# A change to a kernel

A Trainium2 kernel in raw Bass. Each change is traced through the code before it is run; then its result is given, and at the end why.

## The inputs

From the reference program:

~~~python
kernel_name = 'mk_xattn_seq_d4_seqx_r2_4c1af9'
~~~

The reference program's inputs, by name, type and shape:

~~~text
x: float32 [8, 512, 512]
ctx_2048: float32 [8, 512, 1024]
mask_S_fk1: float32 [512]
mask_S_fk0: float32 [512]
L0_xattn_Wq: float32 [512, 1024]
L0_xattn_Wk: float32 [1024, 1024]
L0_xattn_Wv: float32 [1024, 1024]
L0_xattn_Wo: float32 [1024, 512]
L0_xattn_bo: float32 [512]
L0_xattn_token_indices_A: int32 [2]
L0_xattn_token_indices_B: int32 [2]
L1_xattn_wq: float32 [512, 512]
L1_xattn_wk: float32 [1024, 128]
L1_xattn_wv: float32 [1024, 128]
L1_xattn_wo: float32 [512, 512]
L1_xattn_norm_w: float32 [512]
L2_xattn_wq: float32 [512, 512]
L2_xattn_wk: float32 [1024, 128]
L2_xattn_wv: float32 [1024, 128]
L2_xattn_wo: float32 [512, 512]
L2_xattn_norm_w: float32 [512]
L3_xattn_wq: float32 [512, 512]
L3_xattn_wk: float32 [1024, 128]
L3_xattn_wv: float32 [1024, 128]
L3_xattn_wo: float32 [512, 512]
L3_xattn_norm_w: float32 [512]
~~~

## The kernel

This version passes the check below. Parts that the changes do not touch are left out, as marked.

~~~python
from contextlib import ExitStack
import concourse.bass as bass
from concourse import mybir
P = 128
W = 512
F32 = mybir.dt.float32
F32R = mybir.dt.float32r
I32 = mybir.dt.int32
ALU = mybir.AluOpType
ACT = mybir.ActivationFunctionType
AX = mybir.AxisListType
B = 8
C = 512
CT = 1024
S = 512
INNER0 = 1024
INNER = 512
KV = 128
LAYERS = 3
PROJ = INNER0 + LAYERS * KV
KT = S // P
QT = S // P
CK = C // P
EPS = 1e-5
SUPPRESS = 20.0
DMA = 16
SHIFT = 96
BIAS = 64
def as_f32(ap):
    return ap.bitcast(F32)
def project_context(nc, name, ctx_t, weights, scratch, is_k):
    KC = CT // P
    VP = 3
    WB = PROJ // P if is_k else KT * VP
    NCH = KC // 2
    CHUNK_AT = {2 * j + 1: j for j in range(NCH)}
    with ExitStack() as mem:
        def sb(n, shape, dt):
            return mem.enter_context(nc.sbuf_tensor(f"{name}_{n}", shape, dt))
        def sem(n):
            return mem.enter_context(nc.semaphore(f"{name}_{n}"))
# ... lines 42 to 47 left out
        ps = mem.enter_context(nc.psum_tensor(f"{name}_ps", [P, 2, W], F32))
# ... lines 49 to 54 left out
        stored = [sem(f"stored{i}") for i in range(2)]
        w_rows = weights.rearrange("(k p) n -> p k n", p=P)
        taken = out_lo if is_k else out_hi
        def chunk_view(j):
            return raw[:, j % 2, 0:2 * S].rearrange("p (k s) -> p k s", k=2)
        def width(n):
            return W if is_k or n % VP < 2 else LAYERS * KV
        def raw_count(b, j):
            return b * (DMA * NCH // 2) + DMA * (KC // 2 + j // 2 + 1)
        block = mem.enter_context(nc.Block())
        @block.gpsimd
        def _(pool):
            for credit in (taken, *stored):
                pool.sem_inc(credit, 1)
        @block.sync
        def _(sp):
            def load(b, place, j):
                sp.wait_ge(lo_done, place * NCH + KC + j - 1)
                src = ctx_t[b].rearrange("(k p) s -> p k s", p=P)
                sp.dma_start(chunk_view(j), src[:, 2 * j:2 * j + 2, :]).then_inc(raw_in[j % 2], DMA)
            for k in range(KC):
                if k >= 2:
                    sp.wait_ge(lo_done, k - 1)
                sp.dma_start(raw[:, k % 2, :], w_rows[:, k, :]).then_inc(raw_in[k % 2], DMA)
            for j in range(NCH):
                load(0, 0, j)
            with sp.Fori(0, B // 2) as bb:
                for par in range(2):
                    b = bb * 2 + par
                    for n in range(WB):
                        m = par * WB + n
                        sp.wait_ge(taken, 1 + b * WB + n + 1)
                        if is_k:
                            dst = scratch[b, n].rearrange("c p s -> p c s")
                        else:
                            dst = scratch[b, n // VP][:, (n % VP) * W:(n % VP) * W + width(n)]\
                                .rearrange("p (c s) -> p c s", c=1)
                        src = out[m % 2][:, :, 0:width(n)]
                        sp.dma_start(dst, as_f32(src) if is_k else src).then_inc(stored[m % 2], DMA)
                        if n in CHUNK_AT:
                            load((b + 1) % B, b + 1, CHUNK_AT[n])
            for i in range(2):
                sp.wait_ge(stored[i], 1 + DMA * WB * B // 2)
        @block.scalar
        def _(act):
            def round_chunk(place, par, j):
                act.wait_ge(raw_in[j % 2], raw_count(place, j))
                act.activation(c_hi[par][:, 2 * j:2 * j + 2, :], chunk_view(j), ACT.Copy).then_inc(hi_done, 1)
            for k in range(KC):
                act.wait_ge(raw_in[k % 2], DMA * (k // 2 + 1))
                act.activation(w_hi[:, k, :], raw[:, k % 2, :], ACT.Copy).then_inc(hi_done, 1)
            for j in range(NCH):
                round_chunk(0, 0, j)
            with act.Fori(0, B // 2) as bb:
                for par in range(2):
                    b = bb * 2 + par
                    for n in range(WB):
                        m = par * WB + n
                        w = width(n)
                        act.wait_ge(block_done, b * WB + n + 1)
                        act.wait_ge(stored[m % 2], 1 + bb * (DMA * WB) + DMA * (m // 2))
                        act.activation(out[m % 2][:, 0, 0:w], ps[:, m % 2, 0:w], ACT.Copy).then_inc(out_hi, 1)
                        if n in CHUNK_AT:
                            round_chunk(b + 1, 1 - par, CHUNK_AT[n])
        @block.vector
        def _(dve):
            def rest_chunk(place, par, j):
                dve.wait_ge(hi_done, place * NCH + KC + j + 1)
                dve.tensor_tensor(c_lo[par][:, 2 * j:2 * j + 2, :], chunk_view(j),
                                  as_f32(c_hi[par][:, 2 * j:2 * j + 2, :]), ALU.subtract).then_inc(lo_done, 1)
            for k in range(KC):
                dve.wait_ge(hi_done, k + 1)
                dve.tensor_tensor(w_lo[:, k, :], raw[:, k % 2, :], as_f32(w_hi[:, k, :]), ALU.subtract)\
                    .then_inc(lo_done, 1)
            for j in range(NCH):
                rest_chunk(0, 0, j)
            with dve.Fori(0, B // 2) as bb:
                for par in range(2):
                    b = bb * 2 + par
                    for n in range(WB):
                        m = par * WB + n
                        if is_k:
                            dve.wait_ge(out_hi, b * WB + n + 1)
                            dve.tensor_tensor(out[m % 2][:, 1, :], ps[:, m % 2, :], as_f32(out[m % 2][:, 0, :]),
                                              ALU.subtract).then_inc(out_lo, 1)
                        if n in CHUNK_AT:
                            rest_chunk(b + 1, 1 - par, CHUNK_AT[n])
        @block.tensor
        def _(pe):
            with pe.Fori(0, B // 2) as bb:
                for par in range(2):
                    b = bb * 2 + par
                    pe.wait_ge(lo_done, (b + 1) * NCH + KC)
                    for n in range(WB):
                        m = par * WB + n
                        if par == 0 and n < 2:
                            pe.wait_ge(taken, 1 + b * WB)
                        else:
                            pe.wait_ge(taken, 1 + b * WB + n - 1)
                        for k in range(KC):
                            if is_k:
                                pairs = [(w, c[par][:, k, :]) for w, c in ((w_hi, c_hi), (w_hi, c_lo), (w_lo, c_hi))]
                                pairs = [(w[:, k, n * P:(n + 1) * P], c) for w, c in pairs]
                            else:
                                t, c0 = n // VP, (n % VP) * W
                                pairs = [(c[par][:, k, t * P:(t + 1) * P], w[:, k, c0:c0 + width(n)])
                                         for c, w in ((c_hi, w_hi), (c_hi, w_lo), (c_lo, w_hi))]
                            for i, (stationary, moving) in enumerate(pairs):
                                last = pe.matmul(ps[:, m % 2, 0:width(n)], stationary, moving,
                                                 start=(k == 0 and i == 0), stop=(k == KC - 1 and i == 2))
                        last.then_inc(block_done, 1)
class Kind:
    def __init__(self, layers, inner, head, shared_kv):
        self.layers = layers
        self.d = head
        self.T = inner // P
        self.H = P // head
        self.shared = shared_kv
        self.PASS = 4 * head // P
        self.NS = self.H // 2 * KT
        self.M = self.H * QT
        self.KHEADS = 1 if shared_kv else self.H
        assert self.M == 2 * self.NS and self.T % RING == 0
RING = 4
AHEAD = 3
def attention_layers(nc, name, kind, x_in, x_out, k_scratch, v_scratch, wq, wo, norm_w=None, bias=None):
    L, d, T, H, NS, M, PASS = kind.layers, kind.d, kind.T, kind.H, kind.NS, kind.M, kind.PASS
    N = L * B
    has_norm = norm_w is not None
    scale = d ** -0.5
    UT = T // RING
    PV = 2 * KT
    SPLIT_AT = T - AHEAD
    RS = 4 if kind.shared else 1
    XT = CK if has_norm else CK // 2
    XC = CK // XT
    with ExitStack() as mem:
        def sb(n, shape, dt):
            return mem.enter_context(nc.sbuf_tensor(f"{name}_{n}", shape, dt))
        def sem(n):
            return mem.enter_context(nc.semaphore(f"{name}_{n}"))
        wq_hi = sb("wq_hi", [P, CK, T * P], F32R)
        wq_lo = sb("wq_lo", [P, CK, T * P], F32R)
# ... lines 198 to 202 left out
        x_res = sb("x_res", [P, RS, S], F32) if has_norm else x_raw[:, 1:2, :]
# ... lines 204 to 206 left out
        a_lo = sb("a_lo", [P, T, S], F32R)
        q_ops = sb("q_ops", [P, RING, H, PASS, S], F32R)
        k_ops = sb("k_ops", [P, RING, kind.KHEADS, PASS, S], F32R)
        v = sb("v", [P, KT, P], F32)
        probs = sb("probs", [P, NS, 2, S], F32)
        stage = sb("stage", [P, 2, S], F32)
        max_cols = sb("max_cols", [P, P + QT], F32)
        ident = sb("ident", [P, P], F32)
        ones = sb("ones", [P, P if has_norm else d], F32)
        if has_norm:
            w_raw = sb("w_raw", [P, 1, 4 * W], F32)
            qf = sb("qf", [P, S], F32)
            inv = sb("inv", [P, S], F32)
            sq = sb("sq", [P, 2, S], F32)
            ms = sb("ms", [P, 2, S], F32)
            nw = sb("nw", [P, CK], F32)
        else:
# ... lines 224 to 228 left out
            key_no, key_no_i = spare[0:1, 6, :], spare[0:1, 7, :].bitcast(I32)
            b_hi, b_lo = brow.bitcast(F32R), stage[0:2, 0, :].bitcast(F32R)
            ind = [stage[0:1, 1, :].bitcast(F32R), hit[:, 3, :].bitcast(F32R)]
            tok_i = v[0:1, 0, 0:4].bitcast(I32)
            tok, tok_w = v[0:1, 0, 4:8], v[0:1, 0, 8:12]
        ps = mem.enter_context(nc.psum_tensor(f"{name}_ps", [P, 8, W], F32))
        MAXB, OUTB, DENB = (4, 5), 6, 7
        TURNB, QB, SUMB = 4, 5, 5
        OB = (4, 5, 4, 5)
        consts = sem("consts")
        consts_v = sem("consts_v")
        rows_in = sem("rows_in")
        brow_step = sem("brow_step")
        bias_rows = sem("bias_rows")
        rows_set = sem("rows_set")
        w_in = [sem(f"w_in{i}") for i in range(2)]
        nw_in = sem("nw_in")
        w_rounded = sem("w_rounded")
        w_split = sem("w_split")
        x_in_s = sem("x_in")
        x_hi_done = sem("x_hi_done")
        x_split = sem("x_split")
        sq_step = sem("sq_step")
        ssum_done = sem("ssum_done")
        ms_step = sem("ms_step")
# ... lines 254 to 258 left out
        q_in = [sem(f"q_in{i}") for i in range(RING)]
        k_in = [sem(f"k_in{i}") for i in range(RING)]
        v_in = sem("v_in")
        smax = sem("smax")
        reduced = sem("reduced")
# ... lines 264 to 266 left out
        exped = sem("exped")
        pv = sem("pv")
        recip_done = sem("recip_done")
        normed = sem("normed")
        o_hi = sem("o_hi")
        o_lo = sem("o_lo")
        o_proj = sem("o_proj")
        res_in = [sem(f"res_in{i}") for i in range(RS)]
        added = sem("added")
        stored = [sem(f"stored{i}") for i in range(2)]
        def bank(i):
            return ps[:, i, :]
        def k_head(h):
            return 0 if kind.shared else h
        def rows(p):
            return SHIFT if p == PASS - 1 else P
        def place(it, t):
            return (it + 1, t - T) if t >= T else (it, t)
        def ring_count(it, t):
            return it * UT + t // RING + 1
        WCH = 2 * T * P * CK // (4 * W)
        HALF = WCH // 2
        def chunk(w, c):
            src = w.rearrange("(k p) n -> p k n", p=P)
            n = src.shape[1] // HALF
            return src[:, (c % HALF) * n:(c % HALF + 1) * n, :]
        def raw_chunk(c, slot):
            n = (CK if c < HALF else T) // HALF
            return w_raw[:, slot, :].rearrange("p (k n) -> p k n", k=n), range((c % HALF) * n, (c % HALF + 1) * n)
# ... lines 296 to 298 left out
        def _(sp):
            def load_k(it, t, n=None):
                s = t % RING
                b, l = (0, 0) if n is None else (n % B, n // B)
                for i, part in enumerate((0, 1, 0)):
                    at = (i * d) % P
                    dst = as_f32(k_ops[at:at + d, s, :, (i * d) // P, :])
                    if kind.shared:
                        src = k_scratch[b, INNER0 // P + l, part][t * d:(t + 1) * d, :]
                        src = src.rearrange("(h p) s -> p h s", h=1)
                    else:
                        src = k_scratch[b, t, part].rearrange("(h p) s -> p h s", h=H)
                    sp.dma_start(dst, src).then_inc(k_in[s], DMA)
            def load_q(it, t):
                s = t % RING
                sp.wait_ge(q_lo, it * T + t + 1)
                for h in range(H):
                    for i, part in enumerate((qn_hi, qn_hi, qn_lo)):
                        at = (i * d) % P
                        sp.dma_start(as_f32(q_ops[at:at + d, s, h, (i * d) // P, :]),
                                     as_f32(part[h * d:(h + 1) * d, :])).then_inc(q_in[s], DMA)
            def load_v(t, n=None):
                b, l = (0, 0) if n is None else (n % B, n // B)
                src = v_scratch[b].rearrange("k p n -> p k n")
                if kind.shared:
                    sp.dma_start(v[:, :, :], src[:, :, bass.ds(INNER0 + l * KV, KV)]).then_inc(v_in, DMA)
                else:
                    sp.dma_start(v[:, :, :], src[:, :, t * P:(t + 1) * P]).then_inc(v_in, DMA)
            def load_x(b, c):
                src = x_in[b].rearrange("(k p) s -> p k s", p=P)[:, c * XT:(c + 1) * XT, :]
                sp.dma_start(x_raw[:, :, :], src).then_inc(x_in_s, DMA)
            load_x(0, 0)
            if has_norm:
                sp.dma_start(nw[:, :], norm_w[0]).then_inc(nw_in, DMA)
                sp.dma_start(w_raw[:, 0, :].rearrange("p (k n) -> p k n", k=CK), chunk(wq[0], 0)).then_inc(w_in[0], DMA)
            else:
                sp.dma_start(bo_cols[:, :], bias["bo"]).then_inc(rows_in, DMA)
# ... lines 336 to 351 left out
                for c in range(WCH):
                    if c >= 2:
                        sp.wait_ge(w_split, c - 1)
                    if 2 <= c <= XC:
                        sp.wait_ge(x_split, c - 1)
                        load_x(0, c - 1)
                    dst, ks = raw_chunk(c, c % 2)
                    sp.dma_start(dst, chunk((wq if c < HALF else wo)[0], c)).then_inc(w_in[c % 2], DMA)
            for t in range(AHEAD):
                load_k(0, t)
# ... lines 362 to 364 left out
            with sp.Fori(0, N) as it:
                nxt = (it + 1) % N
                for t in range(T):
                    sp.wait_ge(scored, 1 + (it * T + t) * NS)
                    it_q, t_q = place(it, t + AHEAD)
                    load_k(it_q, t_q, it if t + AHEAD < T else nxt)
                    if t == 0:
                        sp.wait_ge(x_split, (it + 1) * XC)
                        for i in range(2):
                            sp.wait_ge(stored[i], 1 + it * (2 * DMA))
                        load_x(nxt % B, 0)
                        if has_norm:
                            with sp.If(it % B == 0):
                                dst = w_raw[:, 0, :].rearrange("p (k n) -> p k n", k=T)
                                sp.wait_ge(w_split, 2 * (it // B) + 1)
                                sp.dma_start(dst, chunk(wo[it // B], 1)).then_inc(w_in[0], DMA)
                    if t == SPLIT_AT:
                        for c in range(1, XC):
                            sp.wait_ge(x_split, (it + 1) * XC + c)
                            load_x(nxt % B, c)
                    if t == SPLIT_AT and has_norm:
                        with sp.If(it % B == B - 1):
                            sp.wait_ge(w_split, 2 * (it // B) + 2)
                            sp.dma_start(w_raw[:, 0, :].rearrange("p (k n) -> p k n", k=CK),
                                         chunk(wq[nxt // B], 0)).then_inc(w_in[0], DMA)
                            sp.dma_start(nw[:, :], norm_w[nxt // B]).then_inc(nw_in, DMA)
                    if t == T - 1:
                        src = x_in[it % B]
                        sp.wait_ge(added, 1 + it * CK)
                        if not has_norm:
                            sp.wait_ge(x_split, (it + 2) * XC)
                        for o in range(RS):
                            sp.dma_start(x_res[:, o, :], src[o * P:(o + 1) * P, :]).then_inc(res_in[o], DMA)
                    if not kind.shared:
                        sp.wait_ge(pv, 1 + (it * T + t + 1) * PV)
                        load_v((t + 1) % T, it if t + 1 < T else nxt)
                    load_q(it_q, t_q)
                if kind.shared:
                    sp.wait_ge(pv, 1 + (it + 1) * (T * PV))
                    load_v(0, nxt)
                for o in range(CK):
                    sp.wait_ge(added, 1 + it * CK + o + 1)
                    sp.dma_start(x_out[it % B][o * P:(o + 1) * P, :], stage[:, o % 2, :]).then_inc(stored[o % 2], DMA)
                    if o + RS < CK:
                        sp.dma_start(x_res[:, (o + RS) % RS, :],
                                     x_in[it % B][(o + RS) * P:(o + RS + 1) * P, :])\
                            .then_inc(res_in[(o + RS) % RS], DMA)
            for i in range(2):
                sp.wait_ge(stored[i], 1 + N * CK // 2 * DMA)
            sp.wait_ge(x_in_s, (N + 1) * XC * DMA)
        @block.gpsimd
        def _(pool):
            for credit in (scored, pv, added, normed, *stored):
                pool.sem_inc(credit, 1)
            pool.memset(ident[:, :], 0.0).then_inc(consts, 1)
            pool.wait_ge(consts, 1)
            pool.affine_select(out=ident[:, :], in_=ident[:, :], compare_op=ALU.not_equal, fill=1.0, base=0,
                               pattern=[[-1, P]], channel_multiplier=1).then_inc(consts, 1)
            if not has_norm:
                pool.iota(key_no_i, pattern=[[1, S]], base=0, channel_multiplier=0).then_inc(consts, 1)
            SQ = 2 * CK - 2
            def split_x(n):
                for c in range(XC):
                    pool.wait_ge(x_hi_done, n * XC + c + 1)
                    for k in range(XT):
                        last = pool.tensor_tensor(x_lo[:, c * XT + k, :], x_raw[:, k, :],
                                                  as_f32(x_hi[:, c * XT + k, :]), ALU.subtract)
                    if not has_norm:
                        last.then_inc(x_split, 1)
                if not has_norm:
                    return
                first = n * SQ
                pool.tensor_tensor(sq[:, 0, :], x_raw[:, 0, :], x_raw[:, 0, :], ALU.mult).then_inc(sq_step, 1)
                for k in range(1, CK):
                    pool.tensor_tensor(sq[:, 1, :], x_raw[:, k, :], x_raw[:, k, :], ALU.mult).then_inc(sq_step, 1)
                    pool.wait_ge(sq_step, first + 2 * k)
                    ins = pool.tensor_tensor(sq[:, 0, :], sq[:, 0, :], sq[:, 1, :], ALU.add)
                    ins.then_inc(x_split if k == CK - 1 else sq_step, 1)
                    if k < CK - 1:
                        pool.wait_ge(sq_step, first + 2 * k + 1)
            def rest_q(it, t):
                if has_norm:
                    pool.wait_ge(q_hi, it * T + t + 1)
                    pool.tensor_tensor(qn_lo[:, :], qf[:, :], as_f32(qn_hi[:, :]), ALU.subtract).then_inc(q_lo, 1)
            def rest_output(it, t):
                pool.wait_ge(o_hi, it * T + t + 1)
                pool.tensor_tensor(a_lo[:, t, :], stage[:, t % 2, :], as_f32(a_hi[:, t, :]), ALU.subtract)\
                    .then_inc(o_lo, 1)
            split_x(0)
            for t in range(AHEAD):
                rest_q(0, t)
            with pool.Fori(0, N) as it:
                for t in range(T):
                    if t > 0:
                        rest_output(it, t - 1)
                    if t == SPLIT_AT:
                        split_x(it + 1)
                    if t == T - 1:
                        rest_output(it, t)
                    rest_q(*place(it, t + AHEAD))
        @block.scalar
        def _(act):
            def round_chunk(c, slot, count, l=0):
                act.wait_ge(w_in[slot], count * DMA)
                raw, ks = raw_chunk(c, slot)
                if c < HALF and has_norm:
                    act.wait_ge(nw_in, (l + 1) * DMA)
                for i, k in enumerate(ks):
                    if c < HALF and has_norm:
                        ins = act.activation(wq_hi[:, k, :], raw[:, i, :], ACT.Copy, scale=nw[:, k:k + 1])
                    else:
                        ins = act.activation((wq_hi if c < HALF else wo_hi)[:, k, :], raw[:, i, :], ACT.Copy)
                ins.then_inc(w_rounded, 1)
            def round_x(n, c):
                act.wait_ge(x_in_s, (n * XC + c + 1) * DMA)
                act.activation(x_hi[:, c * XT:(c + 1) * XT, :], x_raw[:, :, :], ACT.Copy).then_inc(x_hi_done, 1)
            def inv_rms(n):
                act.wait_ge(ms_step, 2 * (n + 1))
                act.activation(inv[:, :], ms[:, 1, :], ACT.Sqrt, scale=scale * scale).then_inc(inv_done, 1)
            def round_q(it, t, first=False):
                if has_norm:
                    act.wait_ge(q_taken, it * T + t + 1)
                else:
                    act.wait_ge(q_proj, it * T + t + 1)
                if not first:
                    it_p, t_p = (it, t - 1) if t > 0 else (it - 1, T - 1)
                    act.wait_ge(q_in[t_p % RING], ring_count(it_p, t_p) * (3 * H * DMA))
                if has_norm:
                    act.activation(qn_hi[:, :], qf[:, :], ACT.Copy).then_inc(q_hi, 1)
                else:
                    act.activation(qn_hi[:, :], bank(QB), ACT.Copy, scale=scale).then_inc(q_hi, 1)
            def shift(it, t):
                act.wait_ge(turned, it * T + t + 1)
                for h in range(H):
                    ins = act.activation(q_ops[SHIFT:SHIFT + 1, t % RING, h, PASS - 1, :],
                                         ps[32 * h:32 * h + 1, TURNB, :], ACT.Copy)
                ins.then_inc(shifted, 1)
            def round_output(it, t):
                act.wait_ge(normed, 1 + it * T + t + 1)
                act.activation(a_hi[:, t, :], stage[:, t % 2, :], ACT.Copy).then_inc(o_hi, 1)
            if has_norm:
                round_x(0, 0)
# ... lines 507 to 516 left out
            with act.Fori(0, N) as it:
                for t in range(T):
                    for s in range(NS):
                        act.wait_ge(scored, 1 + (it * T + t) * NS + s + 1)
                        act.activation(probs[:, s], ps[:, 2 * (s % 2):2 * (s % 2) + 2, :], ACT.Exp)\
                            .then_inc(exped, 1)
                        if t == SPLIT_AT and s % 2 == 1 and s // 2 < XC:
                            round_x(it + 1, s // 2)
                        if t > 0 and s == NS // 2:
                            round_output(it, t - 1)
                        if has_norm and t == 0 and s == NS // 2:
                            with act.If(it % B == 0):
                                round_chunk(1, 0, 2 * (it // B) + 2)
                        if has_norm and t == SPLIT_AT and s == NS // 2:
                            with act.If(it % B == B - 1):
                                round_chunk(0, 0, 2 * (it // B) + 3, it // B + 1)
                    shift(*place(it, t + 1))
                    if has_norm and t == SPLIT_AT:
                        inv_rms(it + 1)
                    if t == T - 1:
                        round_output(it, t)
                    round_q(*place(it, t + AHEAD))
        @block.vector
        def _(dve):
            dve.memset(max_cols[:, :], 0.0).then_inc(consts_v, 1)
            dve.memset(ones[:, :], 1.0).then_inc(consts_v, 1)
            dve.memset(as_f32(q_ops[X0:P, :, :, PASS - 1, :]), 0.0).then_inc(consts_v, 1)
            dve.memset(as_f32(k_ops[X0:P, :, :, PASS - 1, :]), 0.0).then_inc(consts_v, 1)
            dve.wait_ge(consts_v, 4)
            dve.memset(as_f32(k_ops[SHIFT:SHIFT + 1, :, :, PASS - 1, :]), 1.0).then_inc(consts_v, 1)
            if not has_norm:
                dve.wait_ge(rows_in, 5 * DMA)
                dve.wait_ge(consts, 3)
                step = [0]
                def then(ins):
                    step[0] += 1
                    ins.then_inc(brow_step, 1)
                    dve.wait_ge(brow_step, step[0])
                then(dve.tensor_scalar(brow, mrow, -1.0, 1.0, ALU.mult, ALU.add))
# ... lines 556 to 570 left out
            def rest_chunk(c, slot, count):
                dve.wait_ge(w_rounded, count)
                raw, ks = raw_chunk(c, slot)
                hi, lo = (wq_hi, wq_lo) if c < HALF else (wo_hi, wo_lo)
                for i, k in enumerate(ks):
                    if c < HALF and has_norm:
                        ins = dve.scalar_tensor_tensor(out=lo[:, k, :], in0=raw[:, i, :], scalar=nw[:, k:k + 1],
                                                       in1=as_f32(hi[:, k, :]), op0=ALU.mult, op1=ALU.subtract)
                    else:
                        ins = dve.tensor_tensor(lo[:, k, :], raw[:, i, :], as_f32(hi[:, k, :]), ALU.subtract)
                ins.then_inc(w_split, 1)
            def mean_square(n):
                dve.wait_ge(ssum_done, n + 1)
                dve.tensor_scalar(ms[:, 0, :], bank(SUMB), 1.0 / C, EPS, ALU.mult, ALU.add).then_inc(ms_step, 1)
                dve.wait_ge(ms_step, 2 * n + 1)
                dve.reciprocal(ms[:, 1, :], ms[:, 0, :]).then_inc(ms_step, 1)
            def take_q(it, t, first=False):
                if has_norm:
                    dve.wait_ge(q_proj, it * T + t + 1)
                    if not first:
                        dve.wait_ge(q_lo, it * T + t)
                    dve.wait_ge(inv_done, it + 1)
                    dve.tensor_tensor(qf[:, :], bank(QB), inv[:, :], ALU.mult).then_inc(q_taken, 1)
                else:
                    dve.wait_ge(q_hi, it * T + t + 1)
                    dve.scalar_tensor_tensor(out=qn_lo[:, :], in0=bank(QB), scalar=scale, in1=as_f32(qn_hi[:, :]),
                                             op0=ALU.mult, op1=ALU.subtract).then_inc(q_lo, 1)
            def reduce_max(it, t, n):
                dve.wait_ge(smax, (it * T + t) * M + n + 1)
                col = n % QT + 32 * (n // QT)
                dve.tensor_reduce(max_cols[:, col:col + 1], bank(MAXB[n % 2]),
                                  AX.X, ALU.max, negate=True).then_inc(reduced, 1)
            if has_norm:
                rest_chunk(0, 0, 1)
# ... lines 605 to 610 left out
            for n in range(M):
                reduce_max(0, 0, n)
            with dve.Fori(0, N) as it:
                for t in range(T):
                    for n in range(M):
                        reduce_max(*place(it, t + 1), n)
                        if has_norm and t == 0 and n == M // 2:
                            with dve.If(it % B == 0):
                                rest_chunk(1, 0, 2 * (it // B) + 2)
                        if has_norm and t == SPLIT_AT and n == M // 2 + 2:
                            with dve.If(it % B == B - 1):
                                rest_chunk(0, 0, 2 * (it // B) + 3)
                    if has_norm and t == SPLIT_AT:
                        mean_square(it + 1)
                    dve.wait_ge(pv, 1 + (it * T + t + 1) * PV)
                    if t < 2:
                        dve.wait_ge(stored[t], 1 + it * (2 * DMA))
                    else:
                        dve.wait_ge(o_lo, it * T + t - 1)
                    dve.reciprocal(stage[:, t % 2, :], bank(DENB)).then_inc(recip_done, 1)
                    dve.wait_ge(recip_done, it * T + t + 1)
                    dve.tensor_tensor(stage[:, t % 2, :], bank(OUTB), stage[:, t % 2, :], ALU.mult).then_inc(normed, 1)
                    take_q(*place(it, t + AHEAD))
                for o in range(CK):
                    dve.wait_ge(o_proj, it * CK + o + 1)
                    dve.wait_ge(res_in[o % RS], (it * (CK // RS) + o // RS + 1) * DMA)
                    if o >= 2:
                        dve.wait_ge(stored[o % 2], 1 + it * (2 * DMA) + DMA)
                    if has_norm:
                        ins = dve.tensor_tensor(stage[:, o % 2, :], bank(OB[o]), x_res[:, o % RS, :], ALU.add)
                    else:
                        ins = dve.scalar_tensor_tensor(out=stage[:, o % 2, :], in0=bank(OB[o]),
                                                       scalar=bo_cols[:, o:o + 1], in1=x_res[:, o % RS, :],
                                                       op0=ALU.add, op1=ALU.add)
                    ins.then_inc(added, 1)
        @block.tensor
        def _(pe):
            bank_q = q_taken if has_norm else q_lo
            def sum_squares(n):
                pe.wait_ge(x_split, n + 1)
                pe.matmul(bank(SUMB), ones[:, :], sq[:, 0, :], start=True, stop=True).then_inc(ssum_done, 1)
            def project_q(it, t, first=False):
                if t == 0 and not has_norm:
                    pe.wait_ge(x_split, (it + 1) * XC)
                if t == 0 and has_norm:
                    pe.wait_ge(ms_step, 2 * it + 1)
                    if not first:
                        pe.wait_ge(w_split, 2 * (it // B) + 1)
                for k in range(CK):
                    for i, (w, x) in enumerate(((wq_hi, x_hi), (wq_hi, x_lo), (wq_lo, x_hi))):
                        last = pe.matmul(bank(QB), w[:, k, t * P:(t + 1) * P], x[:, k, :],
                                         start=(k == 0 and i == 0), stop=(k == CK - 1 and i == 2))
                last.then_inc(q_proj, 1)
            def maxima(it, t, n):
                s = t % RING
                if n == 0:
                    pe.wait_ge(k_in[s], ring_count(it, t) * (3 * DMA))
                    pe.wait_ge(q_in[s], ring_count(it, t) * (3 * H * DMA))
                elif n >= 2:
                    pe.wait_ge(reduced, (it * T + t) * M + n - 1)
                h, q = n // QT, n % QT
                for p in range(PASS):
                    last = pe.matmul(bank(MAXB[n % 2]), q_ops[0:rows(p), s, h, p, q * P:(q + 1) * P],
                                     k_ops[0:rows(p), s, k_head(h), p, :], start=(p == 0), stop=(p == PASS - 1))
                last.then_inc(smax, 1)
            def turn(it, t):
                pe.wait_ge(reduced, (it * T + t + 1) * M)
                for q in range(QT):
                    last = pe.transpose(ps[:, TURNB, q * P:(q + 1) * P], max_cols[:, q:q + P], ident[:, :])
                last.then_inc(turned, 1)
            def scores(it, t, n):
                s, kt, hp = t % RING, n // (H // 2), n % (H // 2)
                if n == 0:
                    pe.wait_ge(shifted, it * T + t + 1)
                if n >= 2:
                    pe.wait_ge(exped, (it * T + t) * NS + n - 1)
                for j in range(2):
                    h = 2 * hp + j
                    for p in range(PASS):
                        last = pe.matmul(bank(2 * (n % 2) + j), k_ops[:, s, k_head(h), p, kt * P:(kt + 1) * P],
                                         q_ops[:, s, h, p, :], start=(p == 0), stop=(p == PASS - 1))
                last.then_inc(scored, 1)
            def outputs(it, t, kt, part):
                if kt == 0 and part == 0:
                    if kind.shared:
                        if t == 0:
                            pe.wait_ge(v_in, (it + 1) * DMA)
                    else:
                        pe.wait_ge(v_in, (it * T + t + 1) * DMA)
                    pe.wait_ge(normed, 1 + it * T + t)
                pe.wait_ge(exped, (it * T + t) * NS + (kt + 1) * (H // 2))
                for h in range(H):
                    rhs = probs[:, kt * (H // 2) + h // 2, h % 2, :]
                    c0 = (t if kind.shared else h) * d
                    lhs = v[:, kt, c0:c0 + d] if part == 0 else ones[:, 0:d]
                    last = pe.matmul(ps[h * d:(h + 1) * d, OUTB if part == 0 else DENB, :], lhs, rhs,
                                     start=(kt == 0), stop=(kt == KT - 1), skip_group_check=True)
                last.then_inc(pv, 1)
            def project_out(o, tiles):
                for t in tiles:
                    for i, (w, a) in enumerate(((wo_hi, a_hi), (wo_hi, a_lo), (wo_lo, a_hi))):
                        last = pe.matmul(bank(OB[o]), w[:, t, o * P:(o + 1) * P], a[:, t, :],
                                         start=(t == 0 and i == 0), stop=(t == T - 1 and i == 2))
                if T - 1 in tiles:
                    last.then_inc(o_proj, 1)
            pe.wait_ge(consts, 2)
            pe.wait_ge(consts_v, 5)
            if has_norm:
                sum_squares(0)
                pe.wait_ge(w_split, 1)
            else:
                pe.wait_ge(w_split, WCH)
                pe.wait_ge(rows_set, 6 * H * RING * DMA)
            for t in range(AHEAD):
# ... lines 725 to 727 left out
            for n in range(M):
                if n == 1:
                    pe.wait_ge(bank_q, AHEAD)
                maxima(0, 0, n)
            turn(0, 0)
            with pe.Fori(0, N) as it:
                for t in range(T):
                    pieces = [(kt, part) for kt in range(KT) for part in range(2)]
                    for n in range(H // 2):
                        scores(it, t, n)
                    for r in range(NS):
                        if t == 0 and r == 0:
                            pe.wait_ge(added, 1 + it * CK)
                        maxima(*place(it, t + 1), 2 * r)
                        if r == 0:
                            pe.wait_ge(bank_q, it * T + t + AHEAD)
                        maxima(*place(it, t + 1), 2 * r + 1)
                        if H // 2 + r < NS:
                            scores(it, t, H // 2 + r)
                        upto = min((r + 1) * (PV // NS) if H == 2 else r, PV - 1)
                        while PV - len(pieces) < upto:
                            outputs(it, t, *pieces.pop(0))
                    turn(*place(it, t + 1))
                    if has_norm and t == SPLIT_AT:
                        sum_squares(it + 1)
                    for piece in pieces:
                        outputs(it, t, *piece)
                    project_q(*place(it, t + AHEAD))
                if has_norm:
                    pe.wait_ge(w_split, 2 * (it // B) + 2)
                pe.wait_ge(o_lo, (it + 1) * T - 1)
                pe.wait_ge(shifted, (it + 1) * T + 1)
                project_out(0, range(T - 1))
                pe.wait_ge(bank_q, (it + 1) * T + AHEAD)
                project_out(1, range(T - 1))
                pe.wait_ge(o_lo, (it + 1) * T)
                project_out(0, [T - 1])
                project_out(1, [T - 1])
                for o in range(2, CK):
                    pe.wait_ge(added, 1 + it * CK + o - 1)
                    project_out(o, range(T))
def build(nc, a, out):
    k_scratch = nc.dram_tensor("k_scratch", (B, PROJ // P, 2, P, S), F32, kind="Internal").ap()
    v_scratch = nc.dram_tensor("v_scratch", (B, KT, P, PROJ), F32, kind="Internal").ap()
    project_context(nc, "kp", a["ctx_t"], a["wk"], k_scratch, True)
    project_context(nc, "vp", a["ctx_t"], a["wv"], v_scratch, False)
    bias = dict(bo=a["bo"], mask_a=a["mask_a"], mask_b=a["mask_b"], tok_a=a["tok_a"], tok_b=a["tok_b"])
    attention_layers(nc, "a0", Kind(1, INNER0, 64, False), a["x_t"], out, k_scratch, v_scratch,
                     a["wq0"], a["wo0"], bias=bias)
    attention_layers(nc, "a1", Kind(LAYERS, INNER, 32, True), out, out, k_scratch, v_scratch,
                     a["wq"], a["wo"], norm_w=a["norm_w"])
def kernel(**inputs):
# ... lines 780 to 801 left out
    aps = {n: nc.dram_tensor(f"in_{n}", x.shape, mybir.dt.from_np(x.dtype), kind="ExternalInput").ap()
           for n, x in arrays.items()}
    out = nc.dram_tensor("out_t", (B, C, S), F32, kind="ExternalOutput").ap()
# ... lines 805 to 808 left out
~~~

## The check

Each version is built for the chip and then run in the instruction-level simulator with its race detector on. The run must end, and the outputs must be finite and agree with the reference within bounds. A version can fail by a data race, a semaphore race, a deadlock, NaN or inf, wrong values, a read of memory that it has not written, or a refusal by the build. The simulator fills memory that was never written with NaN and refuses most reads of bytes that still belong to an earlier tile. The race detector takes semaphore waits and drains, with what follows from them, as order. Queue order serves between TensorE's matmuls and transposes, except in the row-tile case below; on another engine it does not order a compute instruction's write after an earlier compute instruction's read, whatever the distance. It also counts as data races, when nothing orders them, two engines on one PSUM bank and 32-partition quadrant, reads included; two matmuls from different row tiles of one tiling mode into one bank and quadrant; and two Pool instructions in which different Q7 cores both read or both write the same 16 partitions, the cores being counted from each operand's start partition. A wait on an engine's compute instruction covers its earlier compute instructions. Most reads of SBUF or PSUM bytes last written under another tensor's name are refused, padding included.

## Change 1, to the kernel above

~~~diff
--- before.py
+++ after.py
@@ -186,8 +186,11 @@
     PV = 2 * KT
     SPLIT_AT = T - AHEAD
     RS = 4 if kind.shared else 1
+    RES = 4 if kind.shared else 2
+    UR = CK // RES
     XT = CK if has_norm else CK // 2
     XC = CK // XT
+    SQ = 2 * CK - 1
     with ExitStack() as mem:
         def sb(n, shape, dt):
             return mem.enter_context(nc.sbuf_tensor(f"{name}_{n}", shape, dt))
@@ -210,6 +213,7 @@
         v = sb("v", [P, KT, P], F32)
         probs = sb("probs", [P, NS, 2, S], F32)
         stage = sb("stage", [P, 2, S], F32)
+        results = sb("results", [P, RES, S], F32) if has_norm else stage
         max_cols = sb("max_cols", [P, P + QT], F32)
         ident = sb("ident", [P, P], F32)
         ones = sb("ones", [P, P if has_norm else d], F32)
@@ -234,7 +238,7 @@
         ps = mem.enter_context(nc.psum_tensor(f"{name}_ps", [P, 8, W], F32))
         MAXB, OUTB, DENB = (4, 5), 6, 7
         TURNB, QB, SUMB = 4, 5, 5
-        OB = (4, 5, 4, 5)
+        OB = (4, 5, 2, 3)
         consts = sem("consts")
         consts_v = sem("consts_v")
         rows_in = sem("rows_in")
@@ -273,7 +277,7 @@
         o_proj = sem("o_proj")
         res_in = [sem(f"res_in{i}") for i in range(RS)]
         added = sem("added")
-        stored = [sem(f"stored{i}") for i in range(2)]
+        stored = [sem(f"stored{i}") for i in range(RES)]
         def bank(i):
             return ps[:, i, :]
         def k_head(h):
@@ -370,24 +374,23 @@
                     load_k(it_q, t_q, it if t + AHEAD < T else nxt)
                     if t == 0:
                         sp.wait_ge(x_split, (it + 1) * XC)
-                        for i in range(2):
-                            sp.wait_ge(stored[i], 1 + it * (2 * DMA))
+                        for i in range(RES):
+                            sp.wait_ge(stored[i], 1 + it * (UR * DMA))
                         load_x(nxt % B, 0)
                         if has_norm:
                             with sp.If(it % B == 0):
                                 dst = w_raw[:, 0, :].rearrange("p (k n) -> p k n", k=T)
                                 sp.wait_ge(w_split, 2 * (it // B) + 1)
                                 sp.dma_start(dst, chunk(wo[it // B], 1)).then_inc(w_in[0], DMA)
+                            with sp.If(it % B == B - 1):
+                                sp.wait_ge(w_split, 2 * (it // B) + 2)
+                                sp.dma_start(w_raw[:, 0, :].rearrange("p (k n) -> p k n", k=CK),
+                                             chunk(wq[nxt // B], 0)).then_inc(w_in[0], DMA)
+                                sp.dma_start(nw[:, :], norm_w[nxt // B]).then_inc(nw_in, DMA)
                     if t == SPLIT_AT:
                         for c in range(1, XC):
                             sp.wait_ge(x_split, (it + 1) * XC + c)
                             load_x(nxt % B, c)
-                    if t == SPLIT_AT and has_norm:
-                        with sp.If(it % B == B - 1):
-                            sp.wait_ge(w_split, 2 * (it // B) + 2)
-                            sp.dma_start(w_raw[:, 0, :].rearrange("p (k n) -> p k n", k=CK),
-                                         chunk(wq[nxt // B], 0)).then_inc(w_in[0], DMA)
-                            sp.dma_start(nw[:, :], norm_w[nxt // B]).then_inc(nw_in, DMA)
                     if t == T - 1:
                         src = x_in[it % B]
                         sp.wait_ge(added, 1 + it * CK)
@@ -398,19 +401,21 @@
                     if not kind.shared:
                         sp.wait_ge(pv, 1 + (it * T + t + 1) * PV)
                         load_v((t + 1) % T, it if t + 1 < T else nxt)
-                    load_q(it_q, t_q)
+                    if t < T - 1:
+                        load_q(it_q, t_q)
                 if kind.shared:
                     sp.wait_ge(pv, 1 + (it + 1) * (T * PV))
                     load_v(0, nxt)
                 for o in range(CK):
                     sp.wait_ge(added, 1 + it * CK + o + 1)
-                    sp.dma_start(x_out[it % B][o * P:(o + 1) * P, :], stage[:, o % 2, :]).then_inc(stored[o % 2], DMA)
+                    sp.dma_start(x_out[it % B][o * P:(o + 1) * P, :], results[:, o % RES, :])                        .then_inc(stored[o % RES], DMA)
                     if o + RS < CK:
                         sp.dma_start(x_res[:, (o + RS) % RS, :],
                                      x_in[it % B][(o + RS) * P:(o + RS + 1) * P, :])\
                             .then_inc(res_in[(o + RS) % RS], DMA)
-            for i in range(2):
-                sp.wait_ge(stored[i], 1 + N * CK // 2 * DMA)
+                load_q(it + 1, AHEAD - 1)
+            for i in range(RES):
+                sp.wait_ge(stored[i], 1 + N * UR * DMA)
             sp.wait_ge(x_in_s, (N + 1) * XC * DMA)
         @block.gpsimd
         def _(pool):
@@ -422,24 +427,21 @@
                                pattern=[[-1, P]], channel_multiplier=1).then_inc(consts, 1)
             if not has_norm:
                 pool.iota(key_no_i, pattern=[[1, S]], base=0, channel_multiplier=0).then_inc(consts, 1)
-            SQ = 2 * CK - 2
             def split_x(n):
                 for c in range(XC):
                     pool.wait_ge(x_hi_done, n * XC + c + 1)
                     for k in range(XT):
                         last = pool.tensor_tensor(x_lo[:, c * XT + k, :], x_raw[:, k, :],
                                                   as_f32(x_hi[:, c * XT + k, :]), ALU.subtract)
-                    if not has_norm:
-                        last.then_inc(x_split, 1)
-                if not has_norm:
-                    return
+                    last.then_inc(x_split, 1)
+            def squares(n):
+                pool.wait_ge(x_in_s, (n + 1) * DMA)
                 first = n * SQ
                 pool.tensor_tensor(sq[:, 0, :], x_raw[:, 0, :], x_raw[:, 0, :], ALU.mult).then_inc(sq_step, 1)
                 for k in range(1, CK):
                     pool.tensor_tensor(sq[:, 1, :], x_raw[:, k, :], x_raw[:, k, :], ALU.mult).then_inc(sq_step, 1)
                     pool.wait_ge(sq_step, first + 2 * k)
-                    ins = pool.tensor_tensor(sq[:, 0, :], sq[:, 0, :], sq[:, 1, :], ALU.add)
-                    ins.then_inc(x_split if k == CK - 1 else sq_step, 1)
+                    pool.tensor_tensor(sq[:, 0, :], sq[:, 0, :], sq[:, 1, :], ALU.add).then_inc(sq_step, 1)
                     if k < CK - 1:
                         pool.wait_ge(sq_step, first + 2 * k + 1)
             def rest_q(it, t):
@@ -450,6 +452,8 @@
                 pool.wait_ge(o_hi, it * T + t + 1)
                 pool.tensor_tensor(a_lo[:, t, :], stage[:, t % 2, :], as_f32(a_hi[:, t, :]), ALU.subtract)\
                     .then_inc(o_lo, 1)
+            if has_norm:
+                squares(0)
             split_x(0)
             for t in range(AHEAD):
                 rest_q(0, t)
@@ -462,6 +466,8 @@
                     if t == T - 1:
                         rest_output(it, t)
                     rest_q(*place(it, t + AHEAD))
+                    if has_norm and t == SPLIT_AT - 1:
+                        squares(it + 1)
         @block.scalar
         def _(act):
             def round_chunk(c, slot, count, l=0):
@@ -533,9 +539,9 @@
                     shift(*place(it, t + 1))
                     if has_norm and t == SPLIT_AT:
                         inv_rms(it + 1)
+                    round_q(*place(it, t + AHEAD))
                     if t == T - 1:
                         round_output(it, t)
-                    round_q(*place(it, t + AHEAD))
         @block.vector
         def _(dve):
             dve.memset(max_cols[:, :], 0.0).then_inc(consts_v, 1)
@@ -614,32 +620,32 @@
                 for t in range(T):
                     for n in range(M):
                         reduce_max(*place(it, t + 1), n)
+                        if has_norm and t == SPLIT_AT and n == NS:
+                            mean_square(it + 1)
                         if has_norm and t == 0 and n == M // 2:
                             with dve.If(it % B == 0):
                                 rest_chunk(1, 0, 2 * (it // B) + 2)
                         if has_norm and t == SPLIT_AT and n == M // 2 + 2:
                             with dve.If(it % B == B - 1):
                                 rest_chunk(0, 0, 2 * (it // B) + 3)
-                    if has_norm and t == SPLIT_AT:
-                        mean_square(it + 1)
                     dve.wait_ge(pv, 1 + (it * T + t + 1) * PV)
                     if t < 2:
-                        dve.wait_ge(stored[t], 1 + it * (2 * DMA))
+                        if not has_norm:
+                            dve.wait_ge(stored[t], 1 + it * (2 * DMA))
                     else:
                         dve.wait_ge(o_lo, it * T + t - 1)
                     dve.reciprocal(stage[:, t % 2, :], bank(DENB)).then_inc(recip_done, 1)
+                    take_q(*place(it, t + AHEAD))
                     dve.wait_ge(recip_done, it * T + t + 1)
                     dve.tensor_tensor(stage[:, t % 2, :], bank(OUTB), stage[:, t % 2, :], ALU.mult).then_inc(normed, 1)
-                    take_q(*place(it, t + AHEAD))
                 for o in range(CK):
                     dve.wait_ge(o_proj, it * CK + o + 1)
                     dve.wait_ge(res_in[o % RS], (it * (CK // RS) + o // RS + 1) * DMA)
-                    if o >= 2:
-                        dve.wait_ge(stored[o % 2], 1 + it * (2 * DMA) + DMA)
+                    dve.wait_ge(stored[o % RES], 1 + it * (UR * DMA) + o // RES * DMA)
                     if has_norm:
-                        ins = dve.tensor_tensor(stage[:, o % 2, :], bank(OB[o]), x_res[:, o % RS, :], ALU.add)
+                        ins = dve.tensor_tensor(results[:, o % RES, :], bank(OB[o]), x_res[:, o % RS, :], ALU.add)
                     else:
-                        ins = dve.scalar_tensor_tensor(out=stage[:, o % 2, :], in0=bank(OB[o]),
+                        ins = dve.scalar_tensor_tensor(out=results[:, o % RES, :], in0=bank(OB[o]),
                                                        scalar=bo_cols[:, o:o + 1], in1=x_res[:, o % RS, :],
                                                        op0=ALU.add, op1=ALU.add)
                     ins.then_inc(added, 1)
@@ -647,10 +653,10 @@
         def _(pe):
             bank_q = q_taken if has_norm else q_lo
             def sum_squares(n):
-                pe.wait_ge(x_split, n + 1)
+                pe.wait_ge(sq_step, (n + 1) * SQ)
                 pe.matmul(bank(SUMB), ones[:, :], sq[:, 0, :], start=True, stop=True).then_inc(ssum_done, 1)
             def project_q(it, t, first=False):
-                if t == 0 and not has_norm:
+                if t == 0:
                     pe.wait_ge(x_split, (it + 1) * XC)
                 if t == 0 and has_norm:
                     pe.wait_ge(ms_step, 2 * it + 1)
@@ -734,22 +740,30 @@
                 for t in range(T):
                     pieces = [(kt, part) for kt in range(KT) for part in range(2)]
                     for n in range(H // 2):
+                        if t == 0 and n == 1:
+                            pe.wait_ge(added, 1 + it * CK)
                         scores(it, t, n)
+                    if t == 0 and H == 2:
+                        pe.wait_ge(added, 1 + it * CK)
                     for r in range(NS):
-                        if t == 0 and r == 0:
-                            pe.wait_ge(added, 1 + it * CK)
                         maxima(*place(it, t + 1), 2 * r)
                         if r == 0:
                             pe.wait_ge(bank_q, it * T + t + AHEAD)
-                        maxima(*place(it, t + 1), 2 * r + 1)
+                        summing = has_norm and t == SPLIT_AT and r == NS // 2
+                        if summing:
+                            pe.wait_ge(reduced, (it * T + t + 1) * M + 2 * r)
+                            sum_squares(it + 1)
+                        else:
+                            maxima(*place(it, t + 1), 2 * r + 1)
                         if H // 2 + r < NS:
                             scores(it, t, H // 2 + r)
                         upto = min((r + 1) * (PV // NS) if H == 2 else r, PV - 1)
                         while PV - len(pieces) < upto:
                             outputs(it, t, *pieces.pop(0))
+                        if summing:
+                            pe.wait_ge(ms_step, 2 * it + 3)
+                            maxima(*place(it, t + 1), 2 * r + 1)
                     turn(*place(it, t + 1))
-                    if has_norm and t == SPLIT_AT:
-                        sum_squares(it + 1)
                     for piece in pieces:
                         outputs(it, t, *piece)
                     project_q(*place(it, t + AHEAD))
@@ -763,8 +777,8 @@
                 pe.wait_ge(o_lo, (it + 1) * T)
                 project_out(0, [T - 1])
                 project_out(1, [T - 1])
+                pe.wait_ge(exped, (it + 1) * (T * NS))
                 for o in range(2, CK):
-                    pe.wait_ge(added, 1 + it * CK + o - 1)
                     project_out(o, range(T))
 def build(nc, a, out):
     k_scratch = nc.dram_tensor("k_scratch", (B, PROJ // P, 2, P, S), F32, kind="Internal").ap()
~~~

### Trace

1. Hunks, in order.
- `RES` (a0 2, a1 4), `UR` (2, 1), `SQ = 7`.
- New SBUF tensor `results`, 8 KiB a partition in a1; `stage` itself in a0.
- `OB = (4, 5, 2, 3)`: banks 2, 3 shared with scores.
- `stored` gets `RES` semaphores.
- SP: `stored` counts; next `wq`/`nw` load moved to `t == 0`; last `load_q` moved behind the stores; stores read `results`.
- Pool: `squares` split from `split_x`, issued at `t == SPLIT_AT - 1`; touches `x_raw`, `sq`, `sq_step`, `x_split`.
- ACT: `round_q` before `round_output` at `t == T - 1`.
- DVE: `mean_square` moved to `n == NS`; `stored[t]` wait dropped in a1; `take_q` before the normalising multiply; adds write `results`.
- PE: `sum_squares` waits on `sq_step`, moved into the maxima; `x_split` wait in `project_q`; `added` waits moved; `exped` wait added.

2. Constants. a0: T=8, H=2, NS=4, M=8, XC=2, SPLIT_AT=5. a1: T=4, H=4, NS=8, M=16, XC=1, SPLIT_AT=1, N=24. Some tensor definitions and the prologues are left out, so no space total can be formed.

3. `stored`. a1: each slot gains 16 an iteration over credit 1. DVE waits `1 + 16*it` before writing slot o, which is the previous store; the final wait is `1 + 24*16`. a0: o=0,1 wait `1 + 32*it`, o=2,3 wait `1 + 32*it + 16`, as before. `results` is written by the add before the store's `added` wait. Counts agree.

4. Banks 2, 3 and PE's `added` waits. `project_out(2)` follows `exped >= (it+1)*T*NS`, so every exp has read its banks. Next iteration, a1: score n=0 writes banks 0, 1; n=1 writes 2, 3 after `added >= 1 + it*CK`, all four adds. a0: the wait stands before the r loop, where n=1 is issued. Maxima on banks 4, 5 come later still. Closed by those waits.

5. `squares(it+1)` reads `x_raw`. It waits `x_in_s >= (n+1)*16`; load n+1 is issued only after `x_split >= n+1`, so one load is in flight. `x_split` now comes from the last subtract of `split_x(n)`, issued after `squares(n)`, and a wait covers the engine's earlier instructions. Does `squares(it+1)` overwrite `sq` under `sum_squares(it)`? It follows `rest_q(it, 3)`, which waits `q_hi`, hence `q_taken`, hence `q_proj` of PE at t=0 of `it`, later than that matmul. `sq_step` gains 1+2*3=7 a call; inner waits `first+2`, `+3`, ..., `+6` match, and PE waits for 7.

6. `sum_squares` on bank 5, a1, t=1, r=4. Maxima n=8 writes bank 4; `reduced >= (it*T+2)*16 + 8` covers reduce n=7, the last reader of bank 5. DVE does reduce n=8, then `mean_square`. Maxima n=9 waits `ms_step >= 2*it+3`, which is `2n+1` for n=it+1. The earlier `project_q` result in bank 5 was released by `bank_q` at r=0. No cycle: the `sq_step` wait needs SP's `load_x` at t=0, which needs only earlier work.

7. Weights at `t == 0` of `it % B == 7`. `w_raw` is free at `w_split >= 2l+2`, reached at it=8l. `nw` was read by chunk 0, covered too. `w_in[0]` goes 2l+2 to 2l+3 with one DMA in flight. Rounding stays at `SPLIT_AT`.

8. Cycles from `take_q` and `round_q`. PE `project_q(it,t+3)` does not need `normed` of t, so DVE's earlier `q_proj` wait is met. At t=SPLIT_AT in a1, `project_q(it+1,0)` waits `x_split >= it+2`; Pool first needs `o_hi` of t=0 (ACT, s=4) and `x_hi_done` (s=1), both reachable. `take_q` needs `inv_done`, which ACT gives after `shift`, after `turn`. The deferred `load_q(it+1,2)` is needed by ACT `round_q(it+1,3)` and maxima at t=1, and needs only `q_lo` issued in `it`. `qn_hi` and `qn_lo` are not rewritten before that `q_in` wait. Its target slot 2 was last read by scores (it,2), covered by SP's `scored` wait at t=3.

9. The removed wait: in a1, at `t < 2`, `dve.reciprocal(stage[:, t % 2, :], ...)` now has only the `pv` wait before it. Which earlier accesses touch `stage[:, 0]` at t=0? The latest are the DVE reciprocal and multiply of (it-1, 2), ACT `round_output` and Pool `rest_output` of (it-1, 2). For t=1, those of (it-1, 3). Is Pool's read ordered? PE waits `o_lo >= (it+1)*T` before `project_out(0, [T-1])`; DVE waits `o_proj`, and `pv` of the next iteration comes from later PE instructions. `o_lo` follows `o_hi`, which follows `normed`. So both reads and DVE's own multiply are ordered through `pv`. For it=0 nothing earlier uses `stage` in a1's printed lines.

10. Same-engine neighbours on DVE. `take_q` in a1 writes `qf` after `q_lo >= it*T+t`, unchanged. `mean_square` writes `ms[:,0]`, read earlier by its own reciprocal of n-1; `ssum_done` follows PE instructions that follow `q_taken`, raised by a later DVE instruction. `ms[:,1]` was read by `inv_rms(n-1)`, covered by DVE's `inv_done` wait. `inv` rewritten at t=1 by ACT: last reader is `take_q(it,3)`, covered by ACT's `q_taken` wait at t=0.

11. `x_hi` and `x_lo`. `round_x(it+1)` at t=1, s=1 is unchanged; `scored` follows `project_q(it,3)`. In a1, `project_q` of t=0 formerly relied on PE's `x_split` wait in `sum_squares`; the new direct wait replaces it. In the prologue `sum_squares(0)` waits 7 on `sq_step`, and `project_q(0,0)` waits `x_split >= 1`.

12. Banks OUTB/DENB. `take_q` reads bank 5 while PE could write it? PE's maxima n=1 waits `bank_q >= it*T+t+3`; `project_out(1)` waits `bank_q`. `project_out(0)` on bank 4 follows `shifted`. `outputs` waits `normed`. Unchanged or stronger.

13. `x_res` and DRAM in a1. `x_res` loads at t=3 wait `added`. `x_in` is `out`: `load_x(nxt)` reads a batch stored seven iterations earlier, covered by the `stored` waits at t=0. Stores of `it` follow `added`, which follows `res_in`. In a0 `x_res` aliases `x_raw` slot 1; the loads at `o + RS` are untouched.

14. Slot of `load_k` at t=0, `k_ops` slot 3: last read by scores (it-1,3), covered by `scored >= 1 + it*T*NS`. SP order at the iteration's end: stores need `added`, which needs `o_lo` of T-1, needing ACT `round_output(T-1)`, now behind `round_q(it+1,2)`. That waits `q_in` of (it+1,1), issued by SP at t=T-2, before the stores. In a1 it also waits `q_taken`, which precedes `normed` on DVE. Pool does `rest_output(T-1)` then `rest_q`. No cycle.

15. Space and tail. The 8 KiB of `results` could exceed SBUF. Printed a1 tensors in KiB: `wq` pair 16, `x_res` 8, `a_lo` 8, `q_ops` 32, `k_ops` 8, `probs` 32, `v` 2, `stage` 4, `w_raw` 8, norm buffers 12, small ones 1.5, `results` 8: about 140. The unprinted ones are not summed. At the tail, `squares(N)` needs load N, which SP issues at it=N-1.

16. Weighing. No certain fault was found. The riskiest accesses are the `stage` reciprocal without its wait, closed by `pe.wait_ge(o_lo, (it + 1) * T)` through `pv`, and bank 5, closed by the `reduced` and `ms_step` waits. Space remains open. The forecast is a pass.

Verdict before the run: it passes the check (chance of passing: 72 in 100).

### Result

The version failed with a data race.

~~~text
RaceCondition: Single-core race (core 0)
WRITE(a1_q_ops) without proper synchronization with prior op READ(a0_qn_hi) that updates a0_q_in2 to 1616, but this WRITE only waited on a0_q_in2 >= 1536. The prior op is SDMA packets on HWDGE queue of SP (qSPDynamicHW) engines 0,1,2,3,4,5,6,7,8,9,10,11,12,13,14,15 (#1077 on engine 0).
Prior Instruction I-3111 :  SP DMACopy out=[dt.float32@a0_q_ops_set+529408:[[8192, 64], [1, 512]]] in=[dt.float32@a0_qn_hi_set+32768:[[512, 64], [1, 512]]] queue=qSPDynamicHW mode=Copy oob_is_err=True cce_op=AluOpType.bypass single_packet=False ant_dge_precooked=False  update:S[a0_q_in2]+=16
Current Instruction I-5884 : DVE Memset out=[dt.float32@a1_q_ops_set+786432:[[8192, 32], [1, 8192]]] mode=Const constant=0  update:S[a1_consts_v]++1
~~~

## Trying a fix

The message sets the a1 prologue's memset of `q_ops` rows 96 to 127 against a read of `a0_qn_hi`, whose bytes a1 reuses. The reader is from the last `load_q(it + 1, AHEAD - 1)`. In a0, slot 2 takes 3*H*DMA = 96 a round: one round in the prologue and 16 in the loop reach 1632. The fifth copy of the last round reaches 1616. The largest wait, 1536, covers 16 rounds; `maxima` and `round_q` never wait for the seventeenth. Formerly that `load_q` preceded the stores, so the final `stored` waits covered its reads through ring order. The change moved it behind the stores, and SP ends without waiting for it. SP must wait for the full `q_in` count at its tail, which keeps the deferral and also covers `qn_lo` and the `q_ops` writes. No other load moved behind the stores.

~~~diff
--- before.py
+++ after.py
@@ -418,4 +418,5 @@
                 sp.wait_ge(stored[i], 1 + N * UR * DMA)
             sp.wait_ge(x_in_s, (N + 1) * XC * DMA)
+            sp.wait_ge(q_in[AHEAD - 1], ring_count(N, AHEAD - 1) * (3 * H * DMA))
         @block.gpsimd
         def _(pool):
~~~

`ring_count(N, 2)` is 17 in a0 and 25 in a1, so the wait asks for 1632 and 4800, exactly the totals issued. It stands after every increment and the last `load_q` needs only `q_lo`, so no deadlock follows. SP then ends with all six copies landed, before a1 reuses the bytes. The open risk is a second fault in a1, which the stop in its prologue kept hidden: the bank 5 sharing, `stage` or `squares`. Their orders hold when recounted. Chance of passing: 84 in 100.

The patched version passed the check.

The pass confirms that a wait for slot 2's full count removes the reported race and that the check finds no second fault behind it; the patched version was not run on a chip. The patch is a cure: the last `load_q` lands before SP's part ends. It gives up only that load's overlap with the block's end. Skipping that load on the last trip, where nothing uses it, would be another cure; it was not tried. The prologue's round of slot 2 is inferred from `ring_count`, its lines being left out.

## Why change 1 failed

The rule is the check's: an engine's write must follow a wait that covers an SP DMA's earlier read of the same bytes. Before the change one did, by ring order: a later packet's write, a store's increment included, comes after an earlier packet's read.

On a chip the reported pair spoils only data nobody uses; whether the DMAs' late writes into a0's `q_ops` bytes hit a live a1 tensor depends on unprinted layout.

The trace in hindsight. Step 8 went wrong: "The deferred `load_q(it+1,2)` is needed by ACT `round_q(it+1,3)` and maxima at t=1". It assumed a next trip always waits for the load; at `it = N - 1` none does. Step 15 visited the tail only for "`squares(N)` needs load N" and never listed the DMAs in flight when the block ends.

The printed code showed what follows: `build` next calls `attention_layers` for a1 after the `ExitStack` has freed a0's SBUF, where DVE's first work is memsets. Step 16's "No certain fault was found" follows from that gap.

Step 3's "as before" is false for a0's adds o=0 and o=1, which had no `stored` wait of their own; the new wait asks for the count that DVE already waits for at `t < 2`, so it does no harm. Step 8's "slot 2 was last read by scores (it,2)" holds for a1 only; in a0 it is (it,6), covered by the `scored` wait at t=7. Step 14's "last read by scores (it-1,3)" is likewise a1's alone; in a0 slot 3 was last read by scores (it-1,7), which the wait quoted there also covers. The trace named no second fault, and the patched version met none.

To carry over. When a prefetch DMA in a loop is moved behind the DMAs whose semaphores the closing waits name, run the last trip by hand and check that some wait covers its accesses before the block ends and its SBUF is reused by the next phase. A wait for its own full count covers its reads and writes.
